# A change to a kernel

A Trainium2 kernel in raw Bass. Each change is traced through the code before it is run; then its result is given, and at the end why.

## The inputs

The reference program's inputs, by name, type and shape:

~~~text
x: float32 [32, 128, 128]
ctx_1024: float32 [32, 128, 128]
L0_xattn_Wq: float32 [128, 128]
L0_xattn_bq: float32 [128]
L0_xattn_Wk: float32 [128, 128]
L0_xattn_bk: float32 [128]
L0_xattn_Wv: float32 [128, 128]
L0_xattn_bv: float32 [128]
L0_xattn_Wo: float32 [128, 128]
L0_xattn_bo: float32 [128]
L0_ffn_Win: float32 [128, 64]
L0_ffn_bin_: float32 [64]
L0_ffn_W1: float32 [64, 16]
L0_ffn_b1: float32 [64, 16]
L0_ffn_W2: float32 [64, 16]
L0_ffn_b2: float32 [64]
L0_ffn_Wout: float32 [64, 128]
L0_ffn_bout: float32 [128]
L1_xattn_ln_gamma: float32 [128]
L1_xattn_ln_beta: float32 [128]
L1_xattn_w_q: float32 [128, 1024]
L1_xattn_w_kv: float32 [128, 2048]
L1_xattn_w_out: float32 [1024, 128]
L1_xattn_b_out: float32 [128]
L1_xattn_gate: float32 [1]
L1_ffn_Wg: float32 [128, 8]
L1_ffn_bg: float32 [8]
L1_ffn_W1: float32 [8, 128, 512]
L1_ffn_b1: float32 [8, 512]
L1_ffn_W2: float32 [8, 512, 128]
L1_ffn_b2: float32 [8, 128]
~~~

## The kernel

This version passes the check below. Parts that the changes do not touch are left out, as marked.

~~~python
from contextlib import ExitStack
import concourse.bass as bass
from concourse import mybir
F32 = mybir.dt.float32
F32R = mybir.dt.float32r
F16 = mybir.dt.float16
I32 = mybir.dt.int32
U32 = mybir.dt.uint32
ALU = mybir.AluOpType
ACT = mybir.ActivationFunctionType
AX_X = mybir.AxisListType.X
P = 128
B = 32
J = 4
G = B // J
N = J * P
TOPK = 32
BLANK = -3.0e38
M, INNER = 64, 16
HT = M * INNER // P
HEADS, DH = 16, 64
QUADS = HEADS // 4 * J
E, HID = 8, 512
HC = HID // P
LN_EPS = 1e-5
GATE_EPS = 1e-12
LEAD = 2
A_PH, B_PH, C_PH = range(3)
W2SCALE = 256
PSCALE, VSCALE = 1024, 64
C_NORM, D_NORM = 2 * G, 3 * G
class Own:
    def __init__(self, eng, sem, gone_by):
        self.eng, self.sem, self.gone_by = eng, sem, gone_by
        self.base, self.n, self.i, self.per, self.first = 0, 0, 0, 0, 0
    def loop(self, i, first, per):
        self.base += self.n
        self.i, self.first, self.per, self.n = i, first, per, 0
    def end_loop(self, rounds):
        assert self.n == self.per, f"{self.n} marks in a round, {self.per} said"
        self.base += rounds * self.per
        self.i, self.per, self.first, self.n = 0, 0, 0, 0
# ... lines 43 to 52 stand in the diff
        def sb(name, shape, dt=F32):
            return ctx.enter_context(nc.sbuf_tensor(name, shape, dt))
        def sem(name):
            return ctx.enter_context(nc.semaphore(name))
        x_all = sb("x_all", [P, G, N])
        ctxT_all = sb("ctxT_all", [P, G, N])
        ctx_raw = sb("ctx_raw", [P, N])
        ident = sb("ident", [P, P])
        xn1 = ctx_raw[:, :]
        xn = sb("xn", [P, N])
# ... lines 63 to 72 stand in the diff
        wvo = sb("wvo", [P, P])
        ctxA = hid[:, 0, :]
        qA = hid[:, 1, :]
        kA = hid[:, 2, :]
        vA = hid[:, 3, :]
        sA = hid[:, 4, :]
        work = hid[:, 5, :]
        top8 = sb("top8", [P, 4, J, 8])
        negA = sb("negA", [P, J])
        eA = hid[:, 6, :]
        sumA = sb("sumA", [P, J])
        rA = sb("rA", [P, J])
        ptA = hid[:, 7, :]
        boA = sb("boA", [P, P])
        boB = sb("boB", [P, P])
        boC = sb("boC", [P, P])
        bo_in = sb("bo_in", [P, 3, P])
        vrows = sb("vrows", [8, P])
        w1row = sb("w1row", [HT, P])
        b1row = sb("b1row", [HT, P])
        binrow = sb("binrow", [HT, P])
        w2row = sb("w2row", [HT, P])
        crow = sb("crow", [HT, P])
        moe_b1row = sb("moe_b1row", [E * HC, P])
        cols = sb("cols", [P, 64])
        VC, CC, W2C, B1C = 0, 8, 16, 24
        bcol = sb("bcol", [P, 2, P])
        win = sb("win", [P, M])
        w2o = sb("w2o", [P, HT, P])
        wout0 = sb("wout0", [M, P])
        wzhi = sb("wzhi", [P, HT * P], F32R)
        wzlo = sb("wzlo", [P, HT * P], F32R)
        gate = sb("gate", [P, 1])
        tgate = sb("tgate", [P, 1])
        mhi = sb("mhi", [P, HEADS * P], F32R)
        mlo = sb("mlo", [P, HEADS * P], F32R)
        vohi = sb("vohi", [P, HEADS * P], F32R)
        volo = sb("volo", [P, HEADS * P], F32R)
        chi = sb("chi", [P, N], F32R)
        clo = sb("clo", [P, N], F32R)
        c32 = sb("c32", [P, N])
        vp = sb("vp", [P, 2, HEADS * P])
        qp = sb("qp", [P, HEADS, N // 2])
        pr = hid[:, 0:4, :]
        pt = hid[:, 4:6, :].rearrange("p k n -> p (k n)").bitcast(F16).rearrange("p (a k n) -> p a k n", a=2, n=N)
        pthi, ptlo = pt[:, 0, :, :], pt[:, 1, :, :]
        v16 = vp[:, :, :].rearrange("p j n -> p (j n)").bitcast(F16).rearrange("p (a j n) -> p a j n", a=2, j=2)
        vhi, vlo = v16[:, 0, :, :], v16[:, 1, :, :]
        nmax = sb("nmax", [P, 4, 4])
        psums = sb("psums", [P, 4, 4])
        prec = sb("prec", [P, 4, 4])
        w1hi = sb("w1hi", [P, E * HID], F32R)
        w1lo = sb("w1lo", [P, E * HID], F32R)
        w2hi = sb("w2hi", [P, E * HC, P], F16)
        w2lo = sb("w2lo", [P, E * HC, P], F16)
        h16 = vp[:, :, :].rearrange("p j n -> p (j n)").bitcast(F16).rearrange("p (a k n) -> p a k n", a=2, n=N)
        hhi, hlo = h16[:, 0, :, :], h16[:, 1, :, :]
        wg = sb("wg", [P, E])
        bg = sb("bg", [P, E])
        b2e = sb("b2e", [E, P])
        iota = sb("iota", [P, E])
        iota_i = sb("iota_i", [P, E], I32)
        lg = sb("lg", [P, J, E])
        lmax = sb("lmax", [P, J])
        ge = sb("ge", [P, J, E])
        gs = sb("gs", [P, J])
        gr = sb("gr", [P, J])
        g8 = sb("g8", [P, J, 8])
        gi = sb("gi", [P, J, 8], U32)
        gif = sb("gif", [P, J, 8])
        gm = sb("gm", [P, 2, J, E])
        gnext = sb("gnext", [P, J, E])
        gw = sb("gw", [P, J, E])
        gT = ctx_raw[0:E, :]
        acc = c32
        zb = vp[:, :, :].rearrange("p j n -> p (j n)").rearrange("p (k n) -> p k n", n=N)
        w1_raw = c32
        w2_raw = sb("w2_raw", [P, HC, P])
# ... lines 151 to 169 left out
        ld_x = [sem(f"ld_x{k}") for k in range(3)]
# ... lines 171 to 174 left out
        dve_own = sem("dve_own")
# ... lines 176 to 184 left out
        ctx_turned = sem("ctx_turned")
        ctxA_ok = sem("ctxA_ok")
        x_done = [sem(f"x_done{p}") for p in range(3)]
        a_q, a_k, a_v, a_s, a_t, a_o = map(sem, ("a_q", "a_k", "a_v", "a_s", "a_t", "a_o"))
        a_qe, a_ke, a_ve, a_se, a_te = map(sem, ("a_qe", "a_ke", "a_ve", "a_se", "a_te"))
        a_first = sem("a_first")
# ... lines 191 to 203 left out
        SIGNALS = {
            "pe": (xn_turned, ctx_turned, a_q, a_k, a_v, a_s, a_t, a_o, b_z, b_o, c_fed, c_s, c_t, c_pv,
# ... lines 206 to 208 left out
            "dve": (xn_ok, xsplit_ok, a_first, a_p, c_ve, c_te, c_max, c_rec, c_csplit, d_lgs, d_gate,
                    d_init, d_comb, d_h, *x_done),
            "pool": (pool_own2, c_norm, c_c32, e_split, ctx_kept, xb_ok),
        }
        def start(eng, who):
            for s in SIGNALS[who]:
                eng.sem_inc(s, LEAD)
        NW0, NROWS, NSMALL, NLW, NWO = 4, 14, 10, 3, P // INNER
        def grp(a, i):
            return a[:, bass.ds(i, 1), :].rearrange("p a n -> p (a n)")
        def blk(a, j):
            return a[:, P * j:P * (j + 1)]
        def bank(b):
            return ps[:, b, :]
        def groups(eng, step):
            with eng.Fori(0, G - 1) as i:
                step(i, False)
            step(G - 1, True)
# ... lines 227 to 230 left out
        def feeds(last):
            all_, nq = [], 0
            for s in range(QUADS):
                qs = [f for f in Q_FEEDS.get(s, []) if f[0] < 2 or not last]
                for what in qs[:1] + [None] + qs[1:]:
                    if what is None:
# ... lines 237 to 246 left out
        SETUP_BANKS = (0, 1, 2)
# ... lines 248 to 253 left out
        def _(sp):
# ... lines 255 to 257 left out
            def load_ctx(i):
                if not isinstance(i, int):
                    sp.wait_ge(ctx_turned, LEAD + i)
# ... lines 261 to 263 left out
            sp.dma_start(x_all[:, 0, :].rearrange("p (j d) -> p j d", j=J), x_v[:, 0, :, :]).then_inc(ld_x[0], 16)
# ... lines 265 to 285 left out
            sp.dma_start(x_all[:, 1, :].rearrange("p (j d) -> p j d", j=J), x_v[:, 1, :, :]).then_inc(ld_x[1], 16)
# ... lines 287 to 290 left out
            sp.dma_start(x_all[:, 2:G, :].rearrange("p g (j d) -> p g j d", j=J), x_v[:, 2:G, :, :]).then_inc(ld_x[2], 16)
            with sp.Fori(1, G) as i:
# ... lines 293 to 296 left out
            with sp.Fori(0, G) as i:
# ... lines 298 to 303 left out
        def _(pool):
            start(pool, "pool")
            pool.memset(ident[:, :], 0.0).then_inc(pool_own, 1)
            pool.iota(iota_i[:, :], pattern=[[1, E]], base=0, channel_multiplier=0).then_inc(pool_own, 1)
            pool.wait_ge(pool_own, 2)
            pool.affine_select(out=ident[:, :], in_=ident[:, :], compare_op=ALU.not_equal, fill=1.0, base=0,
# ... lines 310 to 322 left out
            def add_bias(i, count, bias):
                pool.wait_ge(xn_ok, LEAD + count)
                x = grp(x_all, i).rearrange("p (j d) -> p j d", j=J)
                pool.tensor_tensor(x, x, bias[:, :].unsqueeze(1).to_broadcast([P, J, P]), ALU.add).then_inc(xb_ok, 1)
            def keep_ctx(i):
                pool.wait_ge(ctxA_ok, LEAD + i + 1)
                pool.tensor_copy(grp(ctxT_all, i), ctxA).then_inc(ctx_kept, 1)
# ... lines 330 to 338 left out
            def split_expert(e):
# ... lines 340 to 346 left out
                pool.tensor_scalar(raw2, raw2, float(W2SCALE), None, ALU.mult).then_inc(pool_own, 1)
                pool.wait_ge(pool_own, 3 * e + 4)
                pool.tensor_copy(w2, raw2).then_inc(pool_own, 1)
                pool.tensor_tensor(l, raw, w.bitcast(F32), ALU.subtract).then_inc(pool_own2, 1)
                pool.wait_ge(pool_own, 3 * e + 5)
                pool.tensor_tensor(l2, raw2, w2, ALU.subtract).then_inc(e_split, 1)
# ... lines 353 to 363 left out
            with pool.Fori(0, G - 2) as i:
# ... lines 365 to 375 left out
            def c_step(i, last=False):
                add_bias(i, C_NORM + 1 + i, boC)
                for u in range(QUADS):
                    pool.wait_ge(c_rec, LEAD + QUADS * i + u + 1)
                    pv = pr[:, u % 4, :].rearrange("p (a n) -> p a n", n=P)
                    pool.tensor_tensor(pv, pv, prec[:, u % 4, :].unsqueeze(2).to_broadcast([P, 4, P]),
                                       ALU.mult).then_inc(c_norm, 1)
                    if u % 4 == 2 and not last:
                        j = u // 4
                        pool.wait_ge(c_s, LEAD + QUADS * i + 4 * j + 4)
                        pool.tensor_copy(blk(c32, j), blk(grp(ctxT_all, i + 1), j)).then_inc(c_c32, 1)
            with pool.Fori(0, G - 1) as i:
                c_step(i)
            c_step(G - 1, last=True)
        @block.tensor
        def _(pe):
            start(pe, "pe")
            def turn(dst, src, n=P, mark=None):
                ins = pe.transpose(dst, src, ident[0:n, 0:n])
                if mark is not None:
                    ins.then_inc(mark, 1)
            def split_mm(dst, wh, wl, ah, al, mark=None):
# ... lines 398 to 400 left out
                if mark is not None:
                    ins.then_inc(mark, 1)
            def turn_x(n, *free):
# ... lines 404 to 407 left out
                for j in range(J):
                    turn(blk(bank(TURN), j), blk(xn, j), mark=xn_turned if j == J - 1 else None)
            def turn_ctx(i, x_count):
                pe.wait_ge(ld_ctx, 16 * i + 16)
                pe.wait_ge(x32_ok, LEAD + x_count)
                for j in range(J):
                    turn(blk(bank(TURN), j), blk(ctx_raw, j), mark=ctx_turned if j == J - 1 else None)
# ... lines 415 to 434 left out
            def a_turn(g):
                pe.wait_ge(a_p, LEAD + J * g + J)
                pe.wait_ge(x_done[A_PH], LEAD + J * g)
# ... lines 438 to 453 left out
            def b_out(i, js):
                if js[0] == 0:
                    pe.wait_ge(b_r, LEAD + HT * i + HT)
                    pe.wait_ge(x_done[B_PH], LEAD + i)
# ... lines 458 to 463 left out
            def ab_step(i, more=True):
                g = i + 1
                b_hidden(i, g + 1)
                if more:
                    turn_ctx(g + 1, 2 * g + 1)
                b_out(i, (0,))
                if more:
                    a_key(g + 1)
                a_turn(g)
                b_out(i, (1,))
                a_attend(g)
                if more:
                    a_value(g + 1)
                b_out(i, (2,))
                if more:
                    turn_x(2 * g + 1, (ctxA_ok, g + 2))
                    a_query(g + 1, 2 * g + 2)
                    a_scores(g + 1)
                    turn_x(2 * g + 2)
                else:
                    turn_x(2 * g + 1)
                b_out(i, (3,))
# ... lines 486 to 510 left out
            for k in range(3):
                for half in range(2):
                    s = 2 * k + half
# ... lines 514 to 518 left out
                    for a in range(4):
                        src = (wq_raw if k == 0 else wkv_raw[:, 1024 * (k - 1):1024 * k])
                        turn(blk(bank(b), a), blk(src, 4 * half + a), mark=set_pe if a == 3 else None)
# ... lines 522 to 549 left out
            with pe.Fori(0, G - 2) as i:
                ab_step(i)
            ab_step(G - 2, False)
            b_hidden(G - 1, G)
            b_out(G - 1, (0, 1, 2))
            turn_x(C_NORM)
# ... lines 556 to 562 left out
            def c_step(i, first=False, last=False, tail=False):
                order = feeds(last)
# ... lines 565 to 582 left out
                def scores(s):
# ... lines 584 to 588 left out
                    pe.wait_ge(c_exp, LEAD + QUADS * i + (max(s - 1, 0) if first else s - 1))
# ... lines 590 to 593 left out
                def turn_p(u):
                    pe.wait_ge(c_norm, LEAD + QUADS * i + u + 1)
                    pe.wait_ge(c_te, LEAD + QUADS * i + (max(u - 1, 0) if first else u - 1))
                    for a in range(4):
                        turn(blk(bank(2 + u % 2), a), blk(pr[:, u % 4, :], a), mark=c_t if a == 3 else None)
                def attend(u):
# ... lines 600 to 602 left out
                    if q == 0:
                        pe.wait_ge(x_done[C_PH], LEAD + J * i + j)
# ... lines 605 to 612 left out
                for s in range(QUADS, QUADS + 4) if tail else range(QUADS):
# ... lines 614 to 624 left out
                    if s - 3 < QUADS and (s >= 3 or not first):
                        turn_p(s - 3)
                    if s >= 4 or not first:
                        attend(s - 4)
                    if s == 9:
                        turn_x(C_NORM + 1 + i)
# ... lines 631 to 635 left out
            pe.wait_ge(x_done[B_PH], LEAD + G)
            c_step(0, first=True)
            with pe.Fori(1, G - 1) as i:
                c_step(i)
            c_step(G - 1, last=True)
            c_step(G - 1, tail=True)
# ... lines 642 to 646 left out
            def d_step(i, first=False, last=False):
# ... lines 648 to 667 left out
                for s in range(E + 1):
                    if s < E:
                        layer1(s)
                    if s == 0 and not first:
# ... lines 672 to 677 left out
                    if s == 4 and not last:
# ... lines 679 to 686 left out
                    if s == 5 and not last:
                        pe.wait_ge(d_init, LEAD + i + 1)
                        logits(i + 1)
                if last:
                    layer2(E - 1)
            pe.wait_ge(x_done[C_PH], LEAD + B)
            pe.wait_ge(c_te, LEAD + QUADS * G)
            logits(0)
            d_step(0, first=True)
            with pe.Fori(1, G - 1) as i:
                d_step(i)
            d_step(G - 1, last=True)
        @block.scalar
        def _(act):
            start(act, "act")
            def empty_turn(n, aff, *freed):
# ... lines 703 to 705 left out
                if aff:
                    act.activation(x32[:, :], bank(TURN), ACT.Identity, scale=cols[:, VC + 2:VC + 3],
# ... lines 708 to 710 left out
            def empty_ctx(g):
                act.wait_ge(ctx_turned, LEAD + g + 1)
# ... lines 713 to 728 left out
            def a_scores(g):
                act.wait_ge(a_s, LEAD + g + 1)
                act.wait_ge(a_exp, LEAD + g)
                act.activation(sA, bank(5), ACT.Copy, scale=P ** -0.5).then_inc(a_se, 1)
            def a_exps(g):
                act.wait_ge(a_first, LEAD + g + 1)
# ... lines 735 to 748 left out
            def ab_step(i, more=True):
                g = i + 1
                b_hidden(i, range(HT))
                a_exps(g)
                if more:
                    empty_ctx(g + 1)
                    a_key(g + 1)
                a_turned(g)
                if more:
                    a_value(g + 1)
                    empty_turn(2 * g + 1, False, (xsplit_ok, g))
                    a_query(g + 1)
                    a_scores(g + 1)
                    empty_turn(2 * g + 2, False, (a_q, g + 2), (b_z, HT * i + HT))
                else:
                    empty_turn(2 * g + 1, False, (xsplit_ok, g), (b_z, HT * i + HT))
# ... lines 765 to 783 left out
            def per_head(s):
                act.wait_ge(set_pe, 11 + s)
                src = bank(SETUP_BANKS[s % 3]).rearrange("p (a n) -> p a n", n=P)
                if s < 4:
                    act.activation(four_heads(mhi, s), src, ACT.Copy, scale=-1.0 / 8).then_inc(act_own, 1)
                else:
                    act.activation(four_heads(vohi, s), src, ACT.Copy, scale=tgate[:, 0:1]).then_inc(act_own, 1)
# ... lines 791 to 798 left out
            empty_turn(1, False)
            a_query(1)
            a_scores(1)
            for s in range(3, 5):
                per_head(s)
            empty_turn(2, False, (a_q, 2))
            for s in range(5, 8):
                per_head(s)
            with act.Fori(0, G - 2) as i:
                ab_step(i)
            ab_step(G - 2, False)
            b_hidden(G - 1, range(HT))
            empty_turn(C_NORM, True, (b_z, HT * G), (xsplit_ok, G))
            def take_q(f, k):
                act.activation(qp[:, 2 * k:2 * k + 2, :].rearrange("p h n -> p (h n)"), bank(4 + f % 2),
                               ACT.Copy).then_inc(c_qe, 1)
            def c_step(i, first=False, last=False, tail=False):
                for s in range(QUADS, QUADS + 3) if tail else range(QUADS):
                    for f, fs, kind, pair, k, n in feeds(last):
                        if fs != s:
                            continue
                        act.wait_ge(c_fed, LEAD + AHEAD + NF * i + f + 1)
                        if kind == "q":
                            take_q(f, k)
                        else:
                            act.activation(vhi[:, s // 4 % 2, N * (s % 4):N * (s % 4 + 1)], bank(4 + f % 2),
                                           ACT.Copy, scale=float(VSCALE)).then_inc(c_vh, 1)
                    u = s - 1
                    if u < QUADS and (u >= 0 or not first):
                        act.wait_ge(c_max, LEAD + QUADS * i + u + 1)
                        if u >= 4 or not first:
                            act.wait_ge(c_t, LEAD + QUADS * i + u - 3)
                        for a in range(4):
                            ins = act.activation(blk(pr[:, u % 4, :], a), blk(bank(u % 2), a), ACT.Exp, scale=-1.0,
                                                 bias=nmax[:, u % 4, a:a + 1], accum_out=psums[:, u % 4, a:a + 1])
                        ins.then_inc(c_exp, 1)
                    u = s - 3
                    if u < QUADS and (u >= 0 or not first):
                        act.wait_ge(c_t, LEAD + QUADS * i + u + 1)
                        if u >= 2 or not first:
                            act.wait_ge(c_pv, LEAD + QUADS * i + u - 1)
                        act.activation(pthi[:, u % 2, :], bank(2 + u % 2), ACT.Copy,
                                       scale=float(PSCALE)).then_inc(c_th, 1)
                    if s == 10:
                        empty_turn(C_NORM + 1 + i, not last, (xsplit_ok, G + i + 1))
            for f in range(AHEAD):
                act.wait_ge(c_fed, LEAD + f + 1)
                take_q(f, f)
            c_step(0, first=True)
            with act.Fori(1, G - 1) as i:
                c_step(i)
            c_step(G - 1, last=True)
            c_step(G - 1, tail=True)
            def gate_exp(n):
                act.wait_ge(d_lgs, LEAD + n + 1)
                act.activation(ge[:, :, :], lg[:, :, :], ACT.Exp).then_inc(d_ex, 1)
            def d_step(i, last):
                for e in range(E):
                    act.wait_ge(d_h, LEAD + E * i + e - 1)
                    for c in range(HC):
                        act.wait_ge(d_l1, LEAD + E * HC * i + HC * e + c + 1)
                        act.activation(hid[:, HC * (e % 2) + c, :], bank(c), ACT.Gelu,
                                       bias=cols[:, B1C + HC * e + c:B1C + HC * e + c + 1]).then_inc(d_g, 1)
                    if e == 2:
                        act.wait_ge(d_gt, LEAD + i + 1)
                        act.wait_ge(d_b2, LEAD + i)
                        act.activation(gT[:, :], bank(6)[0:E, :], ACT.Copy, scale=float(W2SCALE)).then_inc(d_gte, 1)
                    k = slice(HC * (e % 2), HC * (e % 2 + 1))
                    act.wait_ge(d_g, LEAD + E * HC * i + HC * (e + 1))
                    act.wait_ge(d_l2, LEAD + E * i + e - 1)
                    act.activation(hhi[:, k, :], hid[:, k, :], ACT.Copy).then_inc(d_hi, 1)
                    if e == 4 and not last:
                        empty_turn(D_NORM + 1 + i, False, (d_lg, i + 1))
                    if e == 6 and not last:
                        gate_exp(i + 1)
            gate_exp(0)
            groups(act, d_step)
        @block.vector
# ... lines 877 to 916 stand in the diff
                        own.did(ins)
            MOMENTS, RSTD, SCALE = 2 * J + 1, 11, J - 1
# ... lines 919 to 957 stand in the diff
                dve.wait_ge(xb_ok, LEAD + xb_count)
                own.after()
                for j in range(J):
                    xj = blk(grp(x_all, g), j)
                    dve.scalar_tensor_tensor(xj, blk(bank(6), j), rA[:, j:j + 1], xj, ALU.mult,
                                             ALU.add).then_inc(x_done[A_PH], 1)
            def b_update(i, xb_count):
                dve.wait_ge(b_o, LEAD + i + 1)
# ... lines 966 to 980 stand in the diff
            dve.wait_ge(ld_rows, 16 * NROWS)
            own.did(dve.tensor_tensor(crow[:, :].rearrange("k (q h) -> k q h", h=INNER),
                                      w1row[:, :].rearrange("k (q h) -> k q h", h=INNER),
                                      binrow[:, 0:M // HT].unsqueeze(2).to_broadcast([HT, M // HT, INNER]), ALU.mult))
            own.after()
            dve.tensor_tensor(crow[:, :], crow[:, :], b1row[:, :], ALU.add).then_inc(set_dve, 1)
            dve.wait_ge(set_act, 3)
            own.did(dve.tensor_copy(bcol[:, 0, :], cols[:, VC + 4:VC + 5].to_broadcast([P, P])))
            dve.tensor_copy(bcol[0:M, 1, :], cols[0:M, VC + 5:VC + 6].to_broadcast([M, P])).then_inc(set_dve, 1)
            dve.wait_ge(ld_small, 16 * NSMALL)
            dve.wait_ge(set_pe, 4)
# ... lines 992 to 998 stand in the diff
            own.after()
            own.did(dve.tensor_copy(wzhi[:, :], wz32))
            own.after()
            dve.tensor_tensor(wzlo[:, :], wz32, wzhi[:, :].bitcast(F32), ALU.subtract).then_inc(set_dve, 1)
            a_update(0, 1)
            def per_head(s):
                dve.wait_ge(act_own, 2 + s)
                src = bank(SETUP_BANKS[s % 3]).rearrange("p (a n) -> p a n", n=P)
                if s < 4:
                    dve.scalar_tensor_tensor(four_heads(mlo, s), src, -1.0 / 8, four_heads(mhi, s).bitcast(F32),
                                             ALU.mult, ALU.subtract).then_inc(set_dve, 1)
                else:
                    dve.scalar_tensor_tensor(four_heads(volo, s), src, tgate[:, 0:1], four_heads(vohi, s).bitcast(F32),
                                             ALU.mult, ALU.subtract).then_inc(set_dve, 1)
            dve.wait_ge(ld_wo, 16 * NWO)
# ... lines 1014 to 1021 stand in the diff
            norm(x_all[:, 0, :], 2)
            dve.wait_ge(act_own, 1)
            own.did(dve.tensor_scalar(boC[:, :], bo_in[:, 2, :], tgate[:, 0:1], None, ALU.mult))
            for s in range(3, 5):
                per_head(s)
            split_x(2)
# ... lines 1028 to 1049 stand in the diff
            b_update(G - 1, 2 * G)
            def c_step(i, first=False, last=False, tail=False):
                nxt = None if tail else x_all[:, 0, :] if last else grp(x_all, i + 1)
                for s in range(QUADS, QUADS + 5) if tail else range(QUADS):
                    if s % 4 == 0 and (s >= 8 or not first):
                        j = s // 4 - 2
                        dve.wait_ge(c_pv, LEAD + QUADS * i + 4 * j + 4)
                        if j == 0:
                            dve.wait_ge(xb_ok, LEAD + C_NORM + 1 + i)
                        xj = blk(grp(x_all, i if j >= 0 else i - 1), j % J)
# ... lines 1060 to 1070 stand in the diff
                        own.after()
                        if last:
                            dve.wait_ge(x_done[C_PH], LEAD + J)
                        moments(nxt if last else xn1)
                    if s < QUADS:
                        f = next(f for f, fs, kind, *_ in feeds(last) if (fs, kind) == (s, "v"))
                        v = (s // 4 % 2, slice(N * (s % 4), N * (s % 4 + 1)))
                        dve.wait_ge(c_vh, LEAD + QUADS * i + s + 1)
                        dve.scalar_tensor_tensor(vlo[:, v[0], v[1]], bank(4 + f % 2), float(VSCALE),
                                                 vhi[:, v[0], v[1]], ALU.mult, ALU.subtract).then_inc(c_ve, 1)
                        between()
                        dve.wait_ge(c_s, LEAD + QUADS * i + s + 1)
                        dve.tensor_reduce(nmax[:, s % 4, :], bank(s % 2).rearrange("p (a n) -> p a n", n=P),
                                          AX_X, ALU.min).then_inc(c_max, 1)
                        between()
                    u = s - 2
                    if u < QUADS and (u >= 0 or not first):
                        dve.wait_ge(c_exp, LEAD + QUADS * i + u + 1)
                        if u >= 4 or not first:
                            dve.wait_ge(c_norm, LEAD + QUADS * i + u - 3)
                        dve.reciprocal(prec[:, u % 4, :], psums[:, u % 4, :]).then_inc(c_rec, 1)
                    between()
                    u = s - 3
                    if u < QUADS and (u >= 0 or not first):
                        dve.wait_ge(c_th, LEAD + QUADS * i + u + 1)
                        dve.scalar_tensor_tensor(ptlo[:, u % 2, :], bank(2 + u % 2), float(PSCALE), pthi[:, u % 2, :],
                                                 ALU.mult, ALU.subtract).then_inc(c_te, 1)
                    between()
                    if s == 3 and not last and not tail:
                        scale(nxt)
                    if s == 7:
                        scale(nxt if last else xn1, C_NORM + 1 + i)
                    if s == 11:
                        split_x(C_NORM + 1 + i)
                    if s % 4 == 1:
                        j = s // 4 - 1
                        if j < 0:
                            if not first and not tail:
                                split_ctx(blk(grp(ctxT_all, i), J - 1), J - 1)
                        elif not last and not tail:
                            split_ctx(blk(grp(ctxT_all, i + 1), j), j)
            c_step(0, first=True)
            with dve.Fori(1, G - 1) as i:
                own.loop(i, 1, 2 * NORM + 1 + 1 + J)
                c_step(i)
            own.end_loop(G - 2)
            c_step(G - 1, last=True)
            c_step(G - 1, tail=True)
            def split_h(i, e):
                k = slice(HC * (e % 2), HC * (e % 2 + 1))
                dve.wait_ge(d_l2, LEAD + E * i + e - 1)
                dve.wait_ge(d_hi, LEAD + E * i + e + 1)
                dve.tensor_tensor(hlo[:, k, :], hid[:, k, :], hhi[:, k, :], ALU.subtract).then_inc(d_h, 1)
            def acc_init(i):
                dve.wait_ge(d_b2, LEAD + i + 1)
                dve.wait_ge(d_store, 16 * LEAD + 16 * i)
                dve.tensor_tensor(acc[:, :], grp(x_all, i), bank(6), ALU.add).then_inc(d_init, 1)
                dve.wait_ge(d_init, LEAD + i + 1)
            def bcast(a):
                return a.unsqueeze(2).to_broadcast([P, J, E])
            def gate_logits(n):
                dve.wait_ge(d_lg, LEAD + n + 1)
                own.did(dve.tensor_tensor(lg[:, :, :], bank(6)[:, 0:J * E].rearrange("p (j e) -> p j e", e=E),
                                          bg[:, :].unsqueeze(1).to_broadcast([P, J, E]), ALU.add))
                own.after()
                own.did(dve.tensor_reduce(lmax[:, :], lg[:, :, :], AX_X, ALU.max))
                own.after()
                dve.tensor_tensor(lg[:, :, :], lg[:, :, :], bcast(lmax[:, :]), ALU.subtract).then_inc(d_lgs, 1)
            def two_largest(n):
                dve.wait_ge(d_ex, LEAD + n + 1)
                own.did(dve.tensor_reduce(gs[:, :], ge[:, :, :], AX_X, ALU.add))
                own.after()
                own.did(dve.reciprocal(gr[:, :], gs[:, :]))
                own.after()
                own.did(dve.tensor_tensor(lg[:, :, :], ge[:, :, :], bcast(gr[:, :]), ALU.mult))
                own.after_apart()
                for j in range(J):
                    own.did(dve.max(g8[:, j, :], lg[:, j, :]))
                own.after_apart()
                for j in range(J):
                    own.did(dve.max_index(gi[:, j, :], g8[:, j, :], lg[:, j, :]))
            def gates():
                own.after()
                own.did(dve.tensor_copy(gif[:, :, :], gi[:, :, :]))
                own.after()
                for k in range(2):
                    own.did(dve.tensor_tensor(gm[:, k, :, :], iota[:, :].unsqueeze(1).to_broadcast([P, J, E]),
                                              bcast(gif[:, :, k]), ALU.is_equal))
                own.after()
                own.did(dve.tensor_tensor(gm[:, 0, :, :], gm[:, 0, :, :], gm[:, 1, :, :], ALU.add))
                own.after()
                own.did(dve.tensor_tensor(ge[:, :, :], lg[:, :, :], gm[:, 0, :, :], ALU.mult))
                own.after()
                own.did(dve.tensor_reduce(gs[:, :], ge[:, :, :], AX_X, ALU.add))
                own.after()
                own.did(dve.tensor_scalar(gs[:, :], gs[:, :], GATE_EPS, None, ALU.max))
                own.after()
                own.did(dve.reciprocal(gr[:, :], gs[:, :]))
                own.after()
                own.did(dve.tensor_tensor(gnext[:, :, :], ge[:, :, :], bcast(gr[:, :]), ALU.mult))
            def use_gates(*free):
                own.after()
                for s, v in free:
                    dve.wait_ge(s, LEAD + v)
                dve.tensor_scalar(gw[:, :, :], gnext[:, :, :], 1.0 / W2SCALE, None, ALU.mult).then_inc(d_gate, 1)
            def d_step(i, last):
                dve.wait_ge(d_gate, LEAD + i + 1)
                def combine(e):
                    dve.wait_ge(d_l2, LEAD + E * i + e + 1)
                    for j in range(J):
                        ins = dve.scalar_tensor_tensor(blk(acc, j), blk(bank(4 + e % 2), j), gw[:, j, e:e + 1],
                                                       blk(acc, j), ALU.mult, ALU.add)
                    ins.then_inc(d_comb, 1)
                    dve.wait_ge(d_comb, LEAD + E * i + e + 1)
                for s in range(1, E + 3):
                    if s == E:
                        combine(E - 3)
                        if not last:
                            dve.wait_ge(d_l1, LEAD + E * HC * i + E * HC)
                            split_x(D_NORM + 1 + i)
                            two_largest(i + 1)
                    if s <= E:
                        split_h(i, s - 1)
                    if s == 3:
                        acc_init(i)
                    if s >= 3 and s != E:
                        combine(s - 3)
                    if not last:
# ... lines 1199 to 1205 stand in the diff
                        elif s == 9:
                            gates()
                if not last:
                    use_gates((d_gt, i + 1))
            dve.wait_ge(x_done[C_PH], LEAD + B)
            gate_logits(0)
            two_largest(0)
            gates()
            use_gates()
            GATES = 2 + 3 + 2 * J + 1 + 2 + 1 + 1 + 1 + 1 + 1 + 1
            with dve.Fori(0, G - 1) as i:
                own.loop(i, 0, GATES + NORM + 1)
                d_step(i, False)
            own.end_loop(G - 1)
            d_step(G - 1, True)
_INS = ['x', 'ctx_1024', 'L0_xattn_Wq', 'L0_xattn_bq', 'L0_xattn_Wk', 'L0_xattn_bk', 'L0_xattn_Wv', 'L0_xattn_bv',
        'L0_xattn_Wo', 'L0_xattn_bo', 'L0_ffn_Win', 'L0_ffn_bin_', 'L0_ffn_W1', 'L0_ffn_b1', 'L0_ffn_W2',
        'L0_ffn_b2', 'L0_ffn_Wout', 'L0_ffn_bout', 'L1_xattn_ln_gamma', 'L1_xattn_ln_beta', 'L1_xattn_w_q',
        'L1_xattn_w_kv', 'L1_xattn_w_out', 'L1_xattn_b_out', 'L1_xattn_gate', 'L1_ffn_Wg', 'L1_ffn_bg',
        'L1_ffn_W1', 'L1_ffn_b1', 'L1_ffn_W2', 'L1_ffn_b2']
def kernel(**inputs):
    import numpy as np
    import concourse.bacc as bacc
    from concourse.bass_utils import run_bass_kernel_spmd
    nc = bacc.Bacc("TRN2", target_bir_lowering=False, num_devices=1)
    arrays, t = {}, {}
    for name in _INS:
        a = np.ascontiguousarray(inputs[name])
        arrays[f"in_{name}"] = a
        t[name] = nc.dram_tensor(f"in_{name}", a.shape, mybir.dt.from_np(a.dtype), kind="ExternalInput").ap()
    out = nc.dram_tensor("out_0", (B, P, P), F32, kind="ExternalOutput").ap()
    build(nc, t, out)
    r = run_bass_kernel_spmd(nc, [arrays], core_ids=[0])
    return r.results[0]["out_0"]
~~~

## The check

Each version is built for the chip and then run in the instruction-level simulator with its race detector on. The run must end, and the outputs must be finite and agree with the reference within bounds. A version can fail by a data race, a semaphore race, a deadlock, NaN or inf, wrong values, a read of memory that it has not written, or a refusal by the build. The simulator fills memory that was never written with NaN and refuses most reads of bytes that still belong to an earlier tile.

## Change 1, to the kernel above

~~~diff
--- before.py
+++ after.py
@@ -43,10 +43,11 @@
     def did(self, ins):
         ins.then_inc(self.sem, 1)
         self.n += 1
-    def after(self):
-        self.eng.wait_ge(self.sem, self.i * self.per + (self.base - self.first * self.per + self.n))
-    def after_apart(self):
-        self.after()
+    def after(self, n=None):
+        n = self.n if n is None else n
+        self.eng.wait_ge(self.sem, self.i * self.per + (self.base - self.first * self.per + n))
+    def after_apart(self, n=None):
+        self.after(n)
         self.eng.sem_inc(self.gone_by, 1)
 def build(nc, t, out):
     with ExitStack() as ctx:
@@ -63,10 +64,10 @@
         x32 = sb("x32", [P, N])
         xhi = sb("xhi", [P, N], F32R)
         xlo = sb("xlo", [P, N], F32R)
-        stats = sb("stats", [P, J, 6])
-        mv = sb("mv", [P, J, 2])
-        var = sb("var", [P, J])
-        nwt = sb("nwt", [P, 5, J])
+        stats = sb("stats", [P, 2, J, 6])
+        mv = sb("mv", [P, 2, J, 2])
+        var = sb("var", [P, 2, J])
+        nwt = sb("nwt", [P, 2, 5, J])
         hid = sb("hid", [P, 8, N])
         w0raw = sb("w0raw", [P, 4, P])
         w0T = sb("w0T", [P, 3, P])
@@ -877,40 +878,46 @@
         def _(dve):
             start(dve, "dve")
             own = Own(dve, dve_own, gone_by)
-            def moments(src):
+            def moments(src, k=0):
                 dve.sem_inc(gone_by, 1)
                 for j in range(J):
-                    own.did(dve.bn_stats(stats[:, j, :], blk(src, j)))
+                    own.did(dve.bn_stats(stats[:, k, j, :], blk(src, j)))
                 own.after_apart()
                 for j in range(J):
-                    own.did(dve.bn_aggr(mv[:, j, :], stats[:, j, :]))
-                own.after()
-                own.did(dve.tensor_scalar(var[:, :], mv[:, :, 1], LN_EPS, None, ALU.add))
-            def rstd_steps():
-                half, yy = nwt[:, 3, :], nwt[:, 2, :]
-                steps = [lambda: dve.tensor_scalar(nwt[:, 0, :].bitcast(I32), var[:, :].bitcast(I32), 1, None,
-                                                   ALU.arith_shift_right),
-                         lambda: dve.tensor_scalar(nwt[:, 1, :].bitcast(I32), nwt[:, 0, :].bitcast(I32), -1.0,
-                                                   float(0x5F3759DF), ALU.mult, ALU.add)]
-                for a, b in ((1, 4), (4, 1), (1, 0)):
-                    y, z = nwt[:, a, :], nwt[:, b, :]
-                    steps += [lambda y=y: dve.tensor_tensor(yy, y, y, ALU.mult),
-                              lambda: dve.scalar_tensor_tensor(half, yy, -0.5, var[:, :], ALU.mult, ALU.mult),
-                              lambda y=y, z=z: dve.scalar_tensor_tensor(z, half, 1.5, y, ALU.add, ALU.mult)]
-                return steps
-            def run_step(step):
-                own.after()
-                own.did(step())
-            def rstd():
-                for step in rstd_steps():
-                    run_step(step)
-            def scale(src, n=None):
+                    own.did(dve.bn_aggr(mv[:, k, j, :], stats[:, k, j, :]))
+                own.after()
+                own.did(dve.tensor_scalar(var[:, k, :], mv[:, k, :, 1], LN_EPS, None, ALU.add))
+            class Rstd:
+                def __init__(self, k=0):
+                    v, w = var[:, k, :], nwt[:, k, :, :]
+                    half, yy = w[:, 3, :], w[:, 2, :]
+                    self.steps = [
+                        lambda: dve.tensor_scalar(w[:, 0, :].bitcast(I32), v.bitcast(I32), 1, None,
+                                                  ALU.arith_shift_right),
+                        lambda: dve.tensor_scalar(w[:, 1, :].bitcast(I32), w[:, 0, :].bitcast(I32), -1.0,
+                                                  float(0x5F3759DF), ALU.mult, ALU.add)]
+                    for a, b in ((1, 4), (4, 1), (1, 0)):
+                        y, z = w[:, a, :], w[:, b, :]
+                        self.steps += [
+                            lambda y=y: dve.tensor_tensor(yy, y, y, ALU.mult),
+                            lambda: dve.scalar_tensor_tensor(half, yy, -0.5, v, ALU.mult, ALU.mult),
+                            lambda y=y, z=z: dve.scalar_tensor_tensor(z, half, 1.5, y, ALU.add, ALU.mult)]
+                    self.last = own.n
+                def step(self):
+                    if self.steps:
+                        own.after(self.last)
+                        own.did(self.steps.pop(0)())
+                        self.last = own.n
+                def rest(self):
+                    while self.steps:
+                        self.step()
+            def scale(src, n=None, k=0):
                 if n is not None:
                     dve.wait_ge(xn_turned, LEAD + n)
                 own.after()
                 for j in range(J):
-                    ins = dve.tensor_scalar(blk(xn1 if n is None else xn, j), blk(src, j), mv[:, j, 0:1],
-                                            nwt[:, 0, j:j + 1], ALU.subtract, ALU.mult)
+                    ins = dve.tensor_scalar(blk(xn1 if n is None else xn, j), blk(src, j), mv[:, k, j, 0:1],
+                                            nwt[:, k, 0, j:j + 1], ALU.subtract, ALU.mult)
                     if n is not None and j == J - 1:
                         ins.then_inc(xn_ok, 1)
                     else:
@@ -919,39 +926,47 @@
             NORM = MOMENTS + RSTD + SCALE
             def norm(src, n):
                 moments(src)
-                rstd()
+                Rstd().rest()
                 scale(src, n)
             def split_x(n):
                 dve.wait_ge(x32_ok, LEAD + n + 1)
                 own.did(dve.tensor_copy(xhi[:, :], x32[:, :]))
                 own.after()
                 dve.tensor_tensor(xlo[:, :], x32[:, :], xhi[:, :].bitcast(F32), ALU.subtract).then_inc(xsplit_ok, 1)
-            def choose(g):
+            def choose(g, beside):
                 dve.wait_ge(a_se, LEAD + g + 1)
                 dve.sem_inc(gone_by, 1)
                 for r in range(TOPK // 8):
                     src = sA if r == 0 else work
                     for j in range(J):
                         own.did(dve.max(top8[:, r, j, :], blk(src, j)))
+                    found = own.n
+                    beside.step()
                     if r == 0:
-                        own.after()
+                        own.after(found)
                         dve.wait_ge(a_exp, LEAD + g)
                         own.did(dve.tensor_scalar(negA[:, :], top8[:, 0, :, 0], -1.0, None, ALU.mult))
-                    own.after_apart()
+                        found = own.n
+                    own.after_apart(found)
                     for j in range(J):
                         ins = dve.match_replace(blk(work, j), top8[:, r, j, :], blk(src, j), BLANK)
                         if r == 0 and j == J - 1:
                             ins.then_inc(a_first, 1)
-                            dve.wait_ge(a_first, LEAD + g + 1)
                         else:
                             own.did(ins)
-                    own.after_apart()
+                    blanked = own.n
+                    beside.step()
+                    if r == 0:
+                        dve.wait_ge(a_first, LEAD + g + 1)
+                    own.after_apart(blanked)
                 dve.wait_ge(a_exp, LEAD + g + 1)
                 for j in range(J):
                     dve.scalar_tensor_tensor(blk(eA, j), blk(work, j), BLANK, blk(eA, j), ALU.is_equal, ALU.mult,
                                              accum_out=sumA[:, j:j + 1]).then_inc(a_p, 1)
+                beside.step()
                 dve.wait_ge(a_p, LEAD + J * g + J)
                 own.did(dve.reciprocal(rA[:, :], sumA[:, :]))
+                beside.rest()
             CHOOSE = 8 * J + 1
             def a_update(g, xb_count):
                 dve.wait_ge(a_o, LEAD + g + 1)
@@ -966,15 +981,25 @@
                 dve.wait_ge(xb_ok, LEAD + xb_count)
                 x = grp(x_all, i)
                 dve.tensor_tensor(x, x, bank(2), ALU.add).then_inc(x_done[B_PH], 1)
-            def ab_step(i, more=True):
+            def ab_step(i, phase=0):
                 g = i + 1
-                choose(g)
-                if more:
-                    norm(grp(x_all, i + 2), 2 * g + 1)
+                choose(g, Rstd(1))
+                if phase < 2:
+                    scale(grp(x_all, i + 2), 2 * g + 1, 1)
+                else:
+                    dve.wait_ge(ctx_turned, LEAD + G)
+                    scale(x_all[:, 0, :], None, 1)
                 a_update(g, 2 * i + 2)
                 dve.wait_ge(x_done[A_PH], LEAD + J * g + J)
-                norm(grp(x_all, g), 2 * g + 2 if more else 2 * g + 1)
-                split_x(2 * g + 2 if more else 2 * g + 1)
+                norm(grp(x_all, g), 2 * g + 2 if phase < 2 else 2 * g + 1)
+                if phase == 0:
+                    moments(grp(x_all, i + 3), 1)
+                elif phase == 1:
+                    dve.wait_ge(x_done[B_PH], LEAD + 1)
+                    moments(x_all[:, 0, :], 1)
+                else:
+                    moments(xn1, 1)
+                split_x(2 * g + 2 if phase < 2 else 2 * g + 1)
                 b_update(i, 2 * i + 3)
             dve.wait_ge(ld_x[0], 16)
             norm(x_all[:, 0, :], 0)
@@ -992,7 +1017,9 @@
             own.did(dve.tensor_tensor(boA[:, :], blk(bank(2), 1), bo_in[:, 0, :], ALU.add))
             own.after()
             dve.tensor_tensor(boB[:, :], blk(bank(2), 2), bo_in[:, 1, :], ALU.add).then_inc(set_dve, 1)
-            choose(0)
+            dve.wait_ge(ld_x[1], 16)
+            moments(x_all[:, 1, :], 1)
+            choose(0, Rstd(1))
             own.did(dve.tensor_tensor(wz32.rearrange("p (m h) -> p m h", h=INNER),
                                       w1b.rearrange("p (m h) -> p m h", h=INNER),
                                       win[:, :].unsqueeze(2).to_broadcast([P, M, INNER]), ALU.mult))
@@ -1014,8 +1041,7 @@
             for k in range(HT):
                 ins = dve.tensor_scalar(w2o[:, k, :], woutrep[:, k, :], cols[:, W2C + k:W2C + k + 1], None, ALU.mult)
             ins.then_inc(set_dve, 1)
-            dve.wait_ge(ld_x[1], 16)
-            norm(x_all[:, 1, :], 1)
+            scale(x_all[:, 1, :], 1, 1)
             for s in range(3):
                 per_head(s)
             dve.wait_ge(x_done[A_PH], LEAD + J)
@@ -1028,22 +1054,20 @@
             for s in range(5, 8):
                 per_head(s)
             dve.wait_ge(ld_x[2], 16)
-            with dve.Fori(0, G - 2) as i:
+            moments(x_all[:, 2, :], 1)
+            with dve.Fori(0, G - 3) as i:
                 own.loop(i, 0, CHOOSE + 2 * NORM + 1)
                 ab_step(i)
-            own.end_loop(G - 2)
-            ab_step(G - 2, False)
+            own.end_loop(G - 3)
+            ab_step(G - 3, 1)
+            ab_step(G - 2, 2)
             def split_ctx(src, j):
                 own.did(dve.tensor_copy(blk(chi, j), src))
                 own.after()
                 dve.tensor_tensor(blk(clo, j), src, blk(chi, j).bitcast(F32), ALU.subtract).then_inc(c_csplit, 1)
             dve.wait_ge(ctx_kept, LEAD + 1)
-            dve.wait_ge(x_done[B_PH], LEAD + 1)
-            moments(x_all[:, 0, :])
-            rstd()
-            scale(x_all[:, 0, :])
-            own.after()
-            norm(xn1, C_NORM)
+            Rstd(1).rest()
+            scale(xn1, C_NORM, 1)
             for j in range(J):
                 split_ctx(ctxT_all[:, 0, P * j:P * (j + 1)], j)
             split_x(C_NORM)
@@ -1060,11 +1084,11 @@
                         dve.scalar_tensor_tensor(xj, bank(6)[:, 0:P], 1.0 / (PSCALE * VSCALE), xj, ALU.mult,
                                                  ALU.add).then_inc(x_done[C_PH], 1)
                     if s in (0, 4) and not tail:
-                        steps = rstd_steps()
+                        steps = Rstd()
                     small = s in (0, 1, 2) and not last or s in (4, 5, 6)
                     def between():
-                        if small and steps:
-                            run_step(steps.pop(0))
+                        if small:
+                            steps.step()
                     if s == 0 and not last and not tail:
                         moments(nxt)
                     if s == 4:
@@ -1199,7 +1223,7 @@
                         if s == 1:
                             moments(grp(x_all, i + 1))
                         elif s == 2:
-                            rstd()
+                            Rstd().rest()
                             scale(grp(x_all, i + 1), D_NORM + 1 + i)
                         elif s == 6:
                             gate_logits(i + 1)
~~~

### Trace

1. The diff, in order.
 - `Own.after(n)` and `after_apart(n)` take an optional mark count on `dve_own`.
 - `stats`, `mv`, `var`, `nwt` gain a two-slot axis `k`, a few hundred bytes per partition.
 - `moments(src, k)`, class `Rstd(k)` and `scale(src, n, k)` replace the list of steps. `Rstd` waits on `self.last` instead of the current `own.n`.
 - `choose(g, beside)` threads `Rstd` steps between its own instructions.
 - `ab_step(i, phase)` scales slot 1, then takes slot 1 moments for the next trip. The loop is `G - 3` trips plus two static steps.
 - Setup moves `ld_x[1]` and the moments of group 1 before `choose(0)`.
 - Before phase C, `xn1` is already written in the last `ab_step`.
 - In the C phase `c_step`, `steps = Rstd()` and `between()` calls `steps.step()`.
 - In the D phase, `Rstd().rest()` follows its moments.

2. Mark counts. J=4, so MOMENTS=9, RSTD=11, SCALE=3, NORM=23, CHOOSE=33. One phase-0 trip marks: choose 16 maxes, 15 blanks, 1 negA, 1 reciprocal (33); 11 threaded steps; scale 3; norm 23; moments 9; `split_x` 1. The sum is 80, and `CHOOSE + 2 * NORM + 1` is 33+46+1 = 80. The assertion holds. Threaded steps: two per r over four r, one after the `eA` loop, then `rest()` takes the last 2: 11 in all.

3. Does `Rstd(1)` in `ab_step` wait for its moments? It is built at the top of the step. On trip 0, `own.loop` has moved all earlier marks into `base` and n=0, so `after(0)` waits for `base`, which includes `moments(x_all[:, 2, :], 1)`. On trip 2 it waits for `2*80 + base`, covering the previous trip's moments and `split_x`. After `end_loop(5)`, `base` grows by 400 and n=0. The same holds for phases 1 and 2, and for `choose(0, Rstd(1))`, built just after its moments. Each later step waits for `self.last`, the mark of the step before it. Ordered.

4. `choose` itself. `found = own.n` is taken before `beside.step()`, so `after_apart(found)` waits for the maxes, and for negA when r is 0. The semaphore counts in sum, but the earlier marks lie lower in the same queue; ScalarE/VectorE queues are strict FIFO by the Trainium skill. The final r=0 `match_replace` marks `a_first`, and `dve.wait_ge(a_first, LEAD + g + 1)` still stands before the next read of `work`. Closed.

5. Which data do the moved moments read? Phase 0 with i=0..4 takes groups 3..7, raw groups loaded under the wait on `ld_x[2]`. Pool's `add_bias` waits on `xn_ok`, which the later `scale` raises, so the bias cannot land between moments and scale of the same group unless its count precedes that. Phase 1 (i=5) waits `x_done[B_PH] >= LEAD + 1` before group 0; that is the first B update, made in trip 0. Fine.

6. `xn1` is `ctx_raw`. Phase 2 waits `ctx_turned >= LEAD + G`. The PE issues `turn_ctx(7)` in `ab_step(5)`, one step before, so no cycle is visible. `moments(xn1, 1)` begins without a wait, yet `norm(grp(x_all, g), ...)` stands between and its several `own.after()` cover the four scale marks. Closed.

7. `c_step` count: moments 9, steps 11, scale into xn1 4, moments 9, steps 11, scale 3, `split_x` 1, `split_ctx` 4: 52. `2 * NORM + 1 + 1 + J` is 52. Agrees. `between()` runs four times at each of s=0,1,2, twelve calls for 11 steps; the empty call is skipped by `if self.steps`.

8. What does the first step of `steps` wait for in `c_step`? The order of the lines is:
 `if s in (0, 4) and not tail: steps = Rstd()`, then the definition of `between`, then `if s == 0 and not last and not tail: moments(nxt)`.
 The constructor ends with `self.last = own.n`, so the value is taken before `moments`. Let own.n be m. `moments` marks four `bn_stats` (m+4), waits, four `bn_aggr` (m+8), waits, then `var` (m+9). No wait follows the `var` write.

9. Next on DVE at s=0: `dve.wait_ge(c_vh, ...)`, the `vlo` instruction, and `between()`. That calls `own.after(self.last)`, a wait for m. It is already met, since `moments` itself waited for m+8. Then `tensor_scalar(w[:, 0, :].bitcast(I32), v.bitcast(I32), ...)` reads `var[:, 0, :]`, which mark m+9 produces. In a loop trip i=1 with n=0, the wait is `base`, below the needed `base + 9`.

10. Can something else order the two? `c_vh` comes from ACT after `c_fed` from PE; neither follows from the `var` write of this trip. `vlo` marks `c_ve` and is not waited for by DVE here. One intervening instruction remains, but the Trainium skill says the DRAIN is no visibility fence and that a same-engine read after a write is treated as needing a semaphore; its note that one intervening op hid the stale read is a measurement, not an ordering. Before the change, `run_step` used `own.after()` at call time and so waited for m+9.

11. The same at s=4: `Rstd()` is built, then `own.after()` and `moments(...)` mark nine more, and the first `between()` again waits only for the old count. It occurs in `c_step(0, first=True)`, in every loop trip, and in the last step at s=4. The D phase is sound: `Rstd().rest()` is built at s=2, after the moments of s=1.

12. Weighing. Counts agree, no deadlock appears, and the moved moments have their data. The unwaited read of `var` in phase C is on every schedule of the instruction stream, first at s=0 of `c_step(0, first=True)`. Values may well come out right with an instruction in between, but nothing orders the accesses. The forecast is a data race on `var` between VectorE's write and its own next read.

Verdict before the run: it fails with a data race (chance of passing: 4 in 100).

### Result

The version failed with a data race.

~~~text
RaceCondition: Single-core race (core 0)
READ(var) without proper synchronization with prior op WRITE(var) which is DVE instruction #837, but this READ is only synchronized with DVE instructions through #836.
Prior Instruction I-6883 : DVE TensorScalarPtr wait:S[dve_own]>=706 out=[dt.float32@var_set:[[8, 128], [1, 4]]] in=[dt.float32@mv_set+1:[[16, 128], [2, 4]], 0.00001] op0=AluOpType.add reverse0=False op1=AluOpType.bypass reverse1=False apply_transpose=False is_tensor_scalar_addr=False is_scalar_tensor_tensor=False is_tensor_tensor_scan=False negate_second_output=False  update:S[dve_own]++1
Current Instruction I-6887 : DVE TensorScalarPtr wait:S[dve_own]>=698 out=[dt.int32@nwt_set:[[40, 128], [1, 4]]] in=[dt.int32@var_set:[[8, 128], [1, 4]], 1] op0=AluOpType.arith_shift_right reverse0=False op1=AluOpType.bypass reverse1=False apply_transpose=False is_tensor_scalar_addr=False is_scalar_tensor_tensor=False is_tensor_tensor_scan=False negate_second_output=False  update:S[dve_own]++1
~~~

## Trying a fix

Steps 8 to 11 found this fault. The current instruction's 698 is their m; the prior instruction, the `var` write, itself waits for 706 = m+8 and marks 707. Building `Rstd()` after either `moments` call supplies m+9, at s=0 and s=4 alike.

~~~diff
--- before.py
+++ after.py
@@ -1084,6 +1084,4 @@
                         dve.scalar_tensor_tensor(xj, bank(6)[:, 0:P], 1.0 / (PSCALE * VSCALE), xj, ALU.mult,
                                                  ALU.add).then_inc(x_done[C_PH], 1)
-                    if s in (0, 4) and not tail:
-                        steps = Rstd()
                     small = s in (0, 1, 2) and not last or s in (4, 5, 6)
                     def between():
@@ -1097,4 +1095,6 @@
                             dve.wait_ge(x_done[C_PH], LEAD + J)
                         moments(nxt if last else xn1)
+                    if s in (0, 4) and not tail:
+                        steps = Rstd()
                     if s < QUADS:
                         f = next(f for f, fs, kind, *_ in feeds(last) if (fs, kind) == (s, "v"))
~~~

`self.last` now includes the `var` mark, so the first step waits for 707, and later steps chain from it. `between` looks up `steps` when called, after it is built. No mark or instruction is added, so the trip count stays 52 and no space is used. The wait names work already issued on VectorE, so it cannot deadlock. The D phase and both `Rstd(1)` uses already build after their moments. What remains is a fault hidden later in phase C or D. Chance of passing: 91 in 100.

The patched version passed the check.

The pass confirms the saved count was the fault and that the threaded `choose`, moved moments and early `xn1` scale hold in the simulator; the patched version was not run on a chip. The patch cures the fault and leaves the threaded steps and the moved moments where the change put them. The run did not test the s=0 and s=4 placements apart. The forecast's "both `Rstd(1)` uses" is wrong: three are printed, all built after their moments.

## Why change 1 failed

The deciding rule is that a VectorE read after a VectorE write, with no drain between them, needs a wait that can be met only once the write has completed, here a count on `dve_own` that includes the write's mark. The check enforces it, and the Trainium skill says the compiler treats such a pair the same way. Harm on a chip is unclear: the skill measured that one intervening VectorE op removes the stale read, and `vlo` stands between here.

The trace in hindsight. The forecast was right, and for the real cause. Steps 8 and 9 decided it. Step 12's place, s=0 of `c_step(0, first=True)`, holds: the message does not name the trip, but the `dve_own` marks printed before that call add up to 698. Step 5's argument about the bias order rests partly on left-out Pool lines. The patched version keeps the threaded `choose`, the moved moments and the early `xn1` scale, so its pass settles the doubts in steps 3 to 7 for the simulator only.

To carry over. When a wait's target is saved at construction instead of computed at the call, check that the object is built after the last instruction whose result its first step reads, or that another wait covers that result.
